# Rotated software pipeline across batches: per-batch interaction buffer, separate dense tile, MLP clipping split between Scalar and Vector, and delayed weight loads

A Trainium2 kernel in raw Bass, reviewed for correctness before it was run.

## The reference

~~~python
import numpy as np
import jax
import jax.numpy as jnp
def _softmax(x, axis=-1):
    return jax.nn.softmax(x, axis=axis)
def _gelu(x):
    return jax.nn.gelu(x, approximate=True)
def _silu(x):
    return jax.nn.silu(x)
def _sigmoid(x):
    return jax.nn.sigmoid(x)
def _layernorm(x, axis=-1, eps=1e-05):
    m = jnp.mean(x, axis=axis, keepdims=True)
    v = jnp.var(x, axis=axis, keepdims=True)
    return (x - m) / jnp.sqrt(v + eps)
def _scatter_add(tgt, idx, src, axis=0):
    return tgt.at[idx].add(src)
def _segment_sum(src, seg, n):
    return jax.ops.segment_sum(src, seg, n)
kernel_name = 'mk_dlrm_tower_d1_rec_r8_db30f1'
def setup_inputs(seed: int=0):
    np.random.seed(seed)
    _w = jnp.asarray
    def _rec_inputs():
        import jax
        import jax.numpy as jnp
        _tk = jax.random.key(seed)
        dense_ctx = jax.random.normal(jax.random.fold_in(_tk, 190), (512, 16), jnp.float32)
        ids = jnp.stack([jax.random.randint(jax.random.fold_in(_tk, 200 + f), (512,), 0, v, jnp.int32) for f, v in enumerate([1000, 1250, 1000, 1000, 1000, 1000, 1000, 12500, 1250, 1250, 1000, 12500, 1250, 1000, 1000, 1250, 1250, 1000, 1250, 1250, 1000, 12500, 1000, 1000, 1250, 1000, 1000, 12500, 1000, 1250, 1000, 1000])], axis=1)
        tbl_0 = 0.05 * jax.random.normal(jax.random.fold_in(_tk, 500 + 0), (1000, 256), jnp.float32)
        tbl_1 = 0.05 * jax.random.normal(jax.random.fold_in(_tk, 500 + 1), (1250, 256), jnp.float32)
        tbl_2 = 0.05 * jax.random.normal(jax.random.fold_in(_tk, 500 + 2), (1000, 256), jnp.float32)
        tbl_3 = 0.05 * jax.random.normal(jax.random.fold_in(_tk, 500 + 3), (1000, 256), jnp.float32)
        tbl_4 = 0.05 * jax.random.normal(jax.random.fold_in(_tk, 500 + 4), (1000, 256), jnp.float32)
        tbl_5 = 0.05 * jax.random.normal(jax.random.fold_in(_tk, 500 + 5), (1000, 256), jnp.float32)
        tbl_6 = 0.05 * jax.random.normal(jax.random.fold_in(_tk, 500 + 6), (1000, 256), jnp.float32)
        tbl_7 = 0.05 * jax.random.normal(jax.random.fold_in(_tk, 500 + 7), (12500, 256), jnp.float32)
        tbl_8 = 0.05 * jax.random.normal(jax.random.fold_in(_tk, 500 + 8), (1250, 256), jnp.float32)
        tbl_9 = 0.05 * jax.random.normal(jax.random.fold_in(_tk, 500 + 9), (1250, 256), jnp.float32)
        tbl_10 = 0.05 * jax.random.normal(jax.random.fold_in(_tk, 500 + 10), (1000, 256), jnp.float32)
        tbl_11 = 0.05 * jax.random.normal(jax.random.fold_in(_tk, 500 + 11), (12500, 256), jnp.float32)
        tbl_12 = 0.05 * jax.random.normal(jax.random.fold_in(_tk, 500 + 12), (1250, 256), jnp.float32)
        tbl_13 = 0.05 * jax.random.normal(jax.random.fold_in(_tk, 500 + 13), (1000, 256), jnp.float32)
        tbl_14 = 0.05 * jax.random.normal(jax.random.fold_in(_tk, 500 + 14), (1000, 256), jnp.float32)
        tbl_15 = 0.05 * jax.random.normal(jax.random.fold_in(_tk, 500 + 15), (1250, 256), jnp.float32)
        tbl_16 = 0.05 * jax.random.normal(jax.random.fold_in(_tk, 500 + 16), (1250, 256), jnp.float32)
        tbl_17 = 0.05 * jax.random.normal(jax.random.fold_in(_tk, 500 + 17), (1000, 256), jnp.float32)
        tbl_18 = 0.05 * jax.random.normal(jax.random.fold_in(_tk, 500 + 18), (1250, 256), jnp.float32)
        tbl_19 = 0.05 * jax.random.normal(jax.random.fold_in(_tk, 500 + 19), (1250, 256), jnp.float32)
        tbl_20 = 0.05 * jax.random.normal(jax.random.fold_in(_tk, 500 + 20), (1000, 256), jnp.float32)
        tbl_21 = 0.05 * jax.random.normal(jax.random.fold_in(_tk, 500 + 21), (12500, 256), jnp.float32)
        tbl_22 = 0.05 * jax.random.normal(jax.random.fold_in(_tk, 500 + 22), (1000, 256), jnp.float32)
        tbl_23 = 0.05 * jax.random.normal(jax.random.fold_in(_tk, 500 + 23), (1000, 256), jnp.float32)
        tbl_24 = 0.05 * jax.random.normal(jax.random.fold_in(_tk, 500 + 24), (1250, 256), jnp.float32)
        tbl_25 = 0.05 * jax.random.normal(jax.random.fold_in(_tk, 500 + 25), (1000, 256), jnp.float32)
        tbl_26 = 0.05 * jax.random.normal(jax.random.fold_in(_tk, 500 + 26), (1000, 256), jnp.float32)
        tbl_27 = 0.05 * jax.random.normal(jax.random.fold_in(_tk, 500 + 27), (12500, 256), jnp.float32)
        tbl_28 = 0.05 * jax.random.normal(jax.random.fold_in(_tk, 500 + 28), (1000, 256), jnp.float32)
        tbl_29 = 0.05 * jax.random.normal(jax.random.fold_in(_tk, 500 + 29), (1250, 256), jnp.float32)
        tbl_30 = 0.05 * jax.random.normal(jax.random.fold_in(_tk, 500 + 30), (1000, 256), jnp.float32)
        tbl_31 = 0.05 * jax.random.normal(jax.random.fold_in(_tk, 500 + 31), (1000, 256), jnp.float32)
        _rk = jax.random.fold_in(_tk, 7)
        W_top1 = 0.0441942 * jax.random.normal(jax.random.fold_in(_tk, 801), (512, 512), jnp.float32)
        W_top2 = 0.0441942 * jax.random.normal(jax.random.fold_in(_tk, 802), (512, 256), jnp.float32)
        W_top3 = 0.0625 * jax.random.normal(jax.random.fold_in(_tk, 803), (256, 1), jnp.float32)
        b_top1 = jnp.zeros((512,), jnp.float32)
        b_top2 = jnp.zeros((256,), jnp.float32)
        return (dense_ctx, ids, tbl_0, tbl_1, tbl_2, tbl_3, tbl_4, tbl_5, tbl_6, tbl_7, tbl_8, tbl_9, tbl_10, tbl_11, tbl_12, tbl_13, tbl_14, tbl_15, tbl_16, tbl_17, tbl_18, tbl_19, tbl_20, tbl_21, tbl_22, tbl_23, tbl_24, tbl_25, tbl_26, tbl_27, tbl_28, tbl_29, tbl_30, tbl_31, W_top1, b_top1, W_top2, b_top2, W_top3)
    dense_ctx, ids, tbl_0, tbl_1, tbl_2, tbl_3, tbl_4, tbl_5, tbl_6, tbl_7, tbl_8, tbl_9, tbl_10, tbl_11, tbl_12, tbl_13, tbl_14, tbl_15, tbl_16, tbl_17, tbl_18, tbl_19, tbl_20, tbl_21, tbl_22, tbl_23, tbl_24, tbl_25, tbl_26, tbl_27, tbl_28, tbl_29, tbl_30, tbl_31, W_top1, b_top1, W_top2, b_top2, W_top3 = _rec_inputs()
    def _L0_rec_setup():
        import jax, jax.numpy as jnp
        import numpy as np
        B, N, D = (1024, 32, 256)
        key = jax.random.key(seed)
        x = jax.random.normal(key, (B, N, D), dtype=jnp.float32)
        return {'x': x}
    _L0_rec_all = _L0_rec_setup()
    _L0_rec_in = {k: v for k, v in _L0_rec_all.items() if k in ()}
    del _L0_rec_all
    return {'dense_ctx': dense_ctx, 'ids': ids, 'tbl_0': tbl_0, 'tbl_1': tbl_1, 'tbl_2': tbl_2, 'tbl_3': tbl_3, 'tbl_4': tbl_4, 'tbl_5': tbl_5, 'tbl_6': tbl_6, 'tbl_7': tbl_7, 'tbl_8': tbl_8, 'tbl_9': tbl_9, 'tbl_10': tbl_10, 'tbl_11': tbl_11, 'tbl_12': tbl_12, 'tbl_13': tbl_13, 'tbl_14': tbl_14, 'tbl_15': tbl_15, 'tbl_16': tbl_16, 'tbl_17': tbl_17, 'tbl_18': tbl_18, 'tbl_19': tbl_19, 'tbl_20': tbl_20, 'tbl_21': tbl_21, 'tbl_22': tbl_22, 'tbl_23': tbl_23, 'tbl_24': tbl_24, 'tbl_25': tbl_25, 'tbl_26': tbl_26, 'tbl_27': tbl_27, 'tbl_28': tbl_28, 'tbl_29': tbl_29, 'tbl_30': tbl_30, 'tbl_31': tbl_31, 'W_top1': W_top1, 'b_top1': b_top1, 'W_top2': W_top2, 'b_top2': b_top2, 'W_top3': W_top3}
def reference(dense_ctx, ids, tbl_0, tbl_1, tbl_2, tbl_3, tbl_4, tbl_5, tbl_6, tbl_7, tbl_8, tbl_9, tbl_10, tbl_11, tbl_12, tbl_13, tbl_14, tbl_15, tbl_16, tbl_17, tbl_18, tbl_19, tbl_20, tbl_21, tbl_22, tbl_23, tbl_24, tbl_25, tbl_26, tbl_27, tbl_28, tbl_29, tbl_30, tbl_31, W_top1, b_top1, W_top2, b_top2, W_top3):
    import jax
    import jax.numpy as jnp
    def _L0_rec_ref(x):
        import jax, jax.numpy as jnp
        import numpy as np
        B, N, D = (1024, 32, 256)
        b, n, d = x.shape
        iu, ju = jnp.triu_indices(n, k=1)
        dots = jnp.einsum('bnd,bmd->bnm', x, x)
        return dots[:, iu, ju]
    e = jnp.stack([tbl_0[ids[:, 0]], tbl_1[ids[:, 1]], tbl_2[ids[:, 2]], tbl_3[ids[:, 3]], tbl_4[ids[:, 4]], tbl_5[ids[:, 5]], tbl_6[ids[:, 6]], tbl_7[ids[:, 7]], tbl_8[ids[:, 8]], tbl_9[ids[:, 9]], tbl_10[ids[:, 10]], tbl_11[ids[:, 11]], tbl_12[ids[:, 12]], tbl_13[ids[:, 13]], tbl_14[ids[:, 14]], tbl_15[ids[:, 15]], tbl_16[ids[:, 16]], tbl_17[ids[:, 17]], tbl_18[ids[:, 18]], tbl_19[ids[:, 19]], tbl_20[ids[:, 20]], tbl_21[ids[:, 21]], tbl_22[ids[:, 22]], tbl_23[ids[:, 23]], tbl_24[ids[:, 24]], tbl_25[ids[:, 25]], tbl_26[ids[:, 26]], tbl_27[ids[:, 27]], tbl_28[ids[:, 28]], tbl_29[ids[:, 29]], tbl_30[ids[:, 30]], tbl_31[ids[:, 31]]], axis=1)
    z = _L0_rec_ref(e)
    z = z.reshape(z.shape[0], -1)
    h = jnp.concatenate([z, dense_ctx], axis=1)
    h = jnp.maximum(h @ W_top1 + b_top1, 0.0)
    h = jnp.maximum(h @ W_top2 + b_top2, 0.0)
    y = h @ W_top3
    return y
_drawn_inputs = setup_inputs
def setup_inputs(seed=0):
    import zlib
    import numpy as np
    out = dict(_drawn_inputs(seed))
    spreads = {'b_top1': (0.0, 0.1), 'b_top2': (0.0, 0.1)}
    factors = {}
    for name, (base, spread) in spreads.items():
        noise = np.random.default_rng([zlib.crc32(name.encode()), seed]).standard_normal(out[name].shape)
        drawn = base * np.exp(spread * noise) if base else spread * noise
        out[name] = jnp.asarray(drawn.astype(out[name].dtype))
    for name, factor in factors.items():
        out[name] = (out[name] * factor).astype(out[name].dtype)
    return out
~~~

## The kernel before

This version passed the check below.

~~~python
import numpy as np
FIELDS = 32
DIM = 256
SAMPLES = 512
DENSE = 16
HIDDEN1 = 512
HIDDEN2 = 256
P = 128
SPG = P // FIELDS
BATCH = 128
BATCHES = SAMPLES // BATCH
GROUPS = BATCH // SPG
QUAD = 4
QUADS = GROUPS // QUAD
HALF = GROUPS // 2
CHUNKS = DIM // P
JO = FIELDS // SPG
M1 = HIDDEN1 // P
M2 = HIDDEN2 // P
def build_program(nc, tables, ids, limits, dense_t, w1_in, b1_in, w2_in, b2_in, w3_in, y_out):
    from contextlib import ExitStack
    import concourse.bass as bass
    import concourse.mybir as mybir
    fp32 = mybir.dt.float32
    int32 = mybir.dt.int32
    ALU = mybir.AluOpType
    ACT = mybir.ActivationFunctionType
    with ExitStack() as ctx:
        def sbuf(name, shape, dtype=fp32):
            return ctx.enter_context(nc.sbuf_tensor(name, shape, dtype))
        def psum(name, shape):
            return ctx.enter_context(nc.psum_tensor(name, shape, fp32))
        def sem(name):
            return ctx.enter_context(nc.semaphore(name))
        ids_sb = sbuf("ids_sb", [P, SAMPLES // SPG], int32)
        limits_sb = sbuf("limits_sb", [P, 2])
        rows = [sbuf(f"rows{h}", [P, HALF], int32) for h in range(2)]
        emb = sbuf("emb", [P, GROUPS, DIM])
        embT = sbuf("embT", [P, 2, CHUNKS, QUAD, P])
        dots = sbuf("dots", [P, JO, SAMPLES])
        ident = sbuf("ident", [P, P])
        w1 = sbuf("w1", [P, JO, HIDDEN1])
        w2 = sbuf("w2", [P, M1, HIDDEN2])
        w3 = sbuf("w3", [P, M2])
        b1 = sbuf("b1", [P, M1])
        b2 = sbuf("b2", [P, M2])
        h1T = sbuf("h1T", [P, M1, BATCH])
        h2T = sbuf("h2T", [P, M2, BATCH])
        y_sb = sbuf("y_sb", [1, SAMPLES])
        embT_ps = [[psum(f"embT_ps{r}{c}", [P, QUAD, P]) for c in range(CHUNKS)] for r in range(2)]
        gram_ps = [psum(f"gram_ps{r}", [P, QUAD, P]) for r in range(2)]
        mlp_ps = [psum(f"mlp_ps{r}", [P, QUAD, P]) for r in range(2)]
        h1_ps = [ps[:, 0, :] for ps in (*mlp_ps, *gram_ps)]
        h2_ps = [ps[:, 0, :] for ps in mlp_ps]
        y_ps = mlp_ps[0][0:1, 0, :]
        ids_here = sem("ids_here")
        limits_here = sem("limits_here")
        dense_here = sem("dense_here")
        w1_here = sem("w1_here")
        w2_here = sem("w2_here")
        small_here = [sem(n) for n in ("w3_here", "b1_here", "b2_here")]
        pad_zeroed = sem("pad_zeroed")
        ident_zeroed = sem("ident_zeroed")
        ident_ready = sem("ident_ready")
        rows_ready = sem("rows_ready")
        half_begun = sem("half_begun")
        emb_here = [sem(f"emb_here{n}") for n in range(QUADS)]
        transposed = sem("transposed")
        embT_dve = sem("embT_dve")
        embT_act = sem("embT_act")
        gram_done = sem("gram_done")
        dots_dve = sem("dots_dve")
        dots_act = sem("dots_act")
        h1_done = sem("h1_done")
        h1_ready = sem("h1_ready")
        h2_done = sem("h2_done")
        h2_ready = sem("h2_ready")
        y_done = sem("y_done")
        y_ready = sem("y_ready")
        stored = sem("stored")
        block = ctx.enter_context(nc.Block())
        ACT_S = (0,)
        DVE_S = (1, 2, 3)
        def spread(copy, k, n, s, q, *args):
            first = 1 if q == 0 else 0
            src = gram_ps[n % 2][FIELDS * s:FIELDS * (s + 1), :,
                                 FIELDS * s + JO * q + first:FIELDS * s + JO * (q + 1)]
            at = BATCH * k + GROUPS * s + QUAD * n
            dst = dots[FIELDS * q:FIELDS * (q + 1), first:JO, bass.ds(at, QUAD)]
            return copy(dst, src.rearrange("i g j -> i j g"), *args)
        @block.sync
        def _(sp):
            sp.dma_start(ids_sb[:, :], ids).then_inc(ids_here, 16)
            sp.dma_start(w1[:, :, :], w1_in).then_inc(w1_here, 16)
            sp.dma_start(w2[:, :, :], w2_in).then_inc(w2_here, 16)
            sp.wait_ge(pad_zeroed, 1)
            sp.dma_start(dots[0:DENSE, 0, :], dense_t).then_inc(dense_here, 16)
            sp.wait_ge(y_ready, BATCHES)
            sp.dma_start(y_out.rearrange("b a -> a b"), y_sb[:, :]).then_inc(stored, 16)
            sp.wait_ge(stored, 16)
        @block.gpsimd
        def _(pool):
            def gathers(k):
                for h in range(2):
                    pool.wait_ge(rows_ready, 2 * k + h + 1)
                    pool.sem_inc(half_begun, 1)
                    for g in range(HALF):
                        slot = h * HALF + g
                        pool.indirect_dma_start(
                            emb[:, slot, :], None, tables,
                            bass.IndirectOffsetOnAxis(rows[h][:, g:g + 1], 0),
                        ).then_inc(emb_here[slot // QUAD], 16)
            pool.wait_ge(ident_zeroed, 1)
            pool.affine_select(out=ident[:, :], in_=ident[:, :], compare_op=ALU.not_equal, fill=1.0,
                               base=0, pattern=[[-1, P]], channel_multiplier=1).then_inc(ident_ready, 1)
            with pool.Fori(0, BATCHES) as k:
                gathers(k)
        @block.scalar
        def _(act):
            act.dma_start(limits_sb[:, :], limits).then_inc(limits_here, 16)
            for s, dst, src in zip(small_here, (w3, b1, b2), (w3_in, b1_in, b2_in)):
                act.dma_start(dst[:, :], src).then_inc(s, 16)
            act.wait_ge(small_here[1], 16)
            act.wait_ge(small_here[2], 16)
            def take_embT(k, n):
                act.wait_ge(transposed, QUADS * k + n + 1)
                act.activation(embT[:, n % 2, 1, :, :], embT_ps[n % 2][1][:, :, :],
                               ACT.Copy).then_inc(embT_act, 1)
            def place_dots(k, n):
                act.wait_ge(gram_done, QUADS * k + n + 1)
                for s in ACT_S:
                    for q in range(SPG):
                        last = spread(act.activation, k, n, s, q, ACT.Copy)
                last.then_inc(dots_act, 1)
            def batch(k):
                take_embT(k, 0)
                for n in range(QUADS):
                    if n + 1 < QUADS:
                        take_embT(k, n + 1)
                    place_dots(k, n)
                for m in range(M1):
                    act.wait_ge(h1_done, M1 * k + m + 1)
                    act.activation(h1T[:, m, :], h1_ps[m], ACT.Relu,
                                   bias=b1[:, m:m + 1]).then_inc(h1_ready, 1)
                for m in range(M2):
                    act.wait_ge(h2_done, M2 * k + m + 1)
                    act.activation(h2T[:, m, :], h2_ps[m], ACT.Relu,
                                   bias=b2[:, m:m + 1]).then_inc(h2_ready, 1)
            with act.Fori(0, BATCHES) as k:
                batch(k)
        @block.vector
        def _(dve):
            dve.memset(ident[:, :], 0.0).then_inc(ident_zeroed, 1)
            dve.memset(dots[0:FIELDS, 0, :], 0.0).then_inc(pad_zeroed, 1)
            dve.wait_ge(ids_here, 16)
            dve.wait_ge(limits_here, 16)
            def stage_rows(k, h):
                dve.tensor_scalar(rows[h][:, :], ids_sb[:, bass.ds(GROUPS * k + HALF * h, HALF)],
                                  limits_sb[:, 0:1], limits_sb[:, 1:2],
                                  ALU.min, ALU.add).then_inc(rows_ready, 1)
            def take_embT(k, n):
                dve.wait_ge(transposed, QUADS * k + n + 1)
                dve.tensor_copy(embT[:, n % 2, 0, :, :], embT_ps[n % 2][0][:, :, :]).then_inc(embT_dve, 1)
            def place_dots(k, n):
                dve.wait_ge(gram_done, QUADS * k + n + 1)
                for s in DVE_S:
                    for q in range(SPG):
                        last = spread(dve.tensor_copy, k, n, s, q)
                last.then_inc(dots_dve, 1)
            def batch(k, more):
                take_embT(k, 0)
                for n in range(QUADS):
                    if n + 1 < QUADS:
                        take_embT(k, n + 1)
                    if more and n + 1 == HALF // QUAD:
                        stage_rows(k + 1, 0)
                    if more and n + 1 == QUADS - 1:
                        stage_rows(k + 1, 1)
                    place_dots(k, n)
                dve.wait_ge(y_done, k + 1)
                dve.tensor_copy(y_sb[0:1, bass.ds(BATCH * k, BATCH)], y_ps).then_inc(y_ready, 1)
            stage_rows(0, 0)
            stage_rows(0, 1)
            with dve.Fori(0, BATCHES - 1) as k:
                batch(k, more=True)
            batch(BATCHES - 1, more=False)
        @block.tensor
        def _(pe):
            def transposes(k, n):
                pe.wait_ge(emb_here[n], 16 * QUAD * (k + 1))
                if n >= 2:
                    pe.wait_ge(embT_dve, QUADS * k + n - 1)
                    pe.wait_ge(embT_act, QUADS * k + n - 1)
                for c in range(CHUNKS):
                    for g in range(QUAD):
                        last = pe.transpose(embT_ps[n % 2][c][:, g, :],
                                            emb[:, QUAD * n + g, P * c:P * (c + 1)], ident[:, :])
                last.then_inc(transposed, 1)
            def gram(k, n):
                pe.wait_ge(embT_dve, QUADS * k + n + 1)
                pe.wait_ge(embT_act, QUADS * k + n + 1)
                if n >= 2:
                    pe.wait_ge(dots_dve, QUADS * k + n - 1)
                    pe.wait_ge(dots_act, QUADS * k + n - 1)
                for g in range(QUAD):
                    for c in range(CHUNKS):
                        e = embT[:, n % 2, c, g, :]
                        last = pe.matmul(gram_ps[n % 2][:, g, :], e, e,
                                         start=(c == 0), stop=(c == CHUNKS - 1))
                last.then_inc(gram_done, 1)
            def perceptron(k):
                pe.wait_ge(dots_dve, QUADS * (k + 1))
                pe.wait_ge(dots_act, QUADS * (k + 1))
                for m in range(M1):
                    for j in range(JO):
                        last = pe.matmul(h1_ps[m], w1[:, j, P * m:P * (m + 1)],
                                         dots[:, j, bass.ds(BATCH * k, BATCH)],
                                         start=(j == 0), stop=(j == JO - 1))
                    last.then_inc(h1_done, 1)
                for m in range(M2):
                    for c in range(M1):
                        if m == 0:
                            pe.wait_ge(h1_ready, M1 * k + c + 1)
                        last = pe.matmul(h2_ps[m], w2[:, c, P * m:P * (m + 1)], h1T[:, c, :],
                                         start=(c == 0), stop=(c == M1 - 1))
                    last.then_inc(h2_done, 1)
                for c in range(M2):
                    pe.wait_ge(h2_ready, M2 * k + c + 1)
                    last = pe.matmul(y_ps, w3[:, c:c + 1], h2T[:, c, :],
                                     start=(c == 0), stop=(c == M2 - 1))
                last.then_inc(y_done, 1)
            def batch(k):
                transposes(k, 0)
                for n in range(QUADS):
                    if n + 1 < QUADS:
                        transposes(k, n + 1)
                    gram(k, n)
                perceptron(k)
            pe.wait_ge(ident_ready, 1)
            pe.wait_ge(w1_here, 16)
            pe.wait_ge(w2_here, 16)
            pe.wait_ge(small_here[0], 16)
            pe.wait_ge(dense_here, 16)
            with pe.Fori(0, BATCHES) as k:
                batch(k)
def kernel(**inputs):
    import concourse.bacc as bacc
    from concourse import mybir
    from concourse.bass_utils import run_bass_kernel_spmd
    a = {name: np.asarray(value) for name, value in inputs.items()}
    tables = [a[f"tbl_{f}"] for f in range(FIELDS)]
    heights = np.array([t.shape[0] for t in tables])
    limits = np.stack([np.tile(heights - 1, SPG), np.tile(np.cumsum(heights) - heights, SPG)], axis=1)
    ids = a["ids"].reshape(BATCHES, SPG, GROUPS, FIELDS).transpose(1, 3, 0, 2).reshape(P, SAMPLES // SPG)
    w1 = np.zeros((SPG, FIELDS, JO, HIDDEN1), a["W_top1"].dtype)
    first, second = np.triu_indices(FIELDS, 1)
    w1[second // JO, first, second % JO] = a["W_top1"][:len(first)]
    w1[0, :DENSE, 0] = a["W_top1"][len(first):]
    def by_partition(x):
        return x.reshape(-1, P, x.shape[-1]).transpose(1, 0, 2)
    arrays = {
        "tables": np.concatenate(tables, axis=0),
        "ids": ids,
        "limits": limits.astype(np.float32),
        "dense_t": a["dense_ctx"].T,
        "w1": w1.reshape(P, JO, HIDDEN1),
        "b1": a["b_top1"].reshape(M1, P).T,
        "w2": by_partition(a["W_top2"]),
        "b2": a["b_top2"].reshape(M2, P).T,
        "w3": a["W_top3"].reshape(M2, P).T,
    }
    arrays = {name: np.ascontiguousarray(x) for name, x in arrays.items()}
    nc = bacc.Bacc("TRN2", target_bir_lowering=False, num_devices=1)
    t = {name: nc.dram_tensor(f"in_{name}", x.shape, mybir.dt.from_np(x.dtype), kind="ExternalInput").ap()
         for name, x in arrays.items()}
    y = nc.dram_tensor("y", (SAMPLES, 1), mybir.dt.float32, kind="ExternalOutput").ap()
    build_program(nc, t["tables"], t["ids"], t["limits"], t["dense_t"], t["w1"], t["b1"], t["w2"],
                  t["b2"], t["w3"], y)
    r = run_bass_kernel_spmd(nc, [{f"in_{name}": x for name, x in arrays.items()}], core_ids=[0])
    return r.results[0]["y"]
~~~

## The change

The change overlaps one batch's perceptron with the start of the next batch: the first two quads of batch k+1 are transposed and evacuated around layer 1 of batch k. The interaction buffer `dots` shrinks to one batch, samples are renumbered so each quad covers 16 consecutive samples, and the dense features move to their own tile that is copied in once per batch. Bias and ReLU work is split between the Scalar and Vector engines with separate semaphores. The large weight loads wait for the first gathers, so the embedding rows arrive first.

~~~diff
--- before.py
+++ after.py
@@ -14,8 +14,9 @@
 QUADS = GROUPS // QUAD
 HALF = GROUPS // 2
 CHUNKS = DIM // P
 JO = FIELDS // SPG
+QUAD_SAMPLES = QUAD * SPG
 M1 = HIDDEN1 // P
 M2 = HIDDEN2 // P
 def build_program(nc, tables, ids, limits, dense_t, w1_in, b1_in, w2_in, b2_in, w3_in, y_out):
     from contextlib import ExitStack
@@ -36,9 +37,10 @@
         limits_sb = sbuf("limits_sb", [P, 2])
         rows = [sbuf(f"rows{h}", [P, HALF], int32) for h in range(2)]
         emb = sbuf("emb", [P, GROUPS, DIM])
         embT = sbuf("embT", [P, 2, CHUNKS, QUAD, P])
-        dots = sbuf("dots", [P, JO, SAMPLES])
+        dots = sbuf("dots", [P, JO, BATCH])
+        dense = sbuf("dense", [FIELDS, SAMPLES])
         ident = sbuf("ident", [P, P])
         w1 = sbuf("w1", [P, JO, HIDDEN1])
         w2 = sbuf("w2", [P, M1, HIDDEN2])
         w3 = sbuf("w3", [P, M2])
@@ -71,31 +73,35 @@
         gram_done = sem("gram_done")
         dots_dve = sem("dots_dve")
         dots_act = sem("dots_act")
         h1_done = sem("h1_done")
-        h1_ready = sem("h1_ready")
+        h1_act = sem("h1_act")
+        h1_dve = sem("h1_dve")
         h2_done = sem("h2_done")
-        h2_ready = sem("h2_ready")
+        h2_act = sem("h2_act")
+        h2_dve = sem("h2_dve")
         y_done = sem("y_done")
         y_ready = sem("y_ready")
         stored = sem("stored")
         block = ctx.enter_context(nc.Block())
         ACT_S = (0,)
         DVE_S = (1, 2, 3)
-        def spread(copy, k, n, s, q, *args):
+        def spread(copy, n, s, q, *args):
             first = 1 if q == 0 else 0
             src = gram_ps[n % 2][FIELDS * s:FIELDS * (s + 1), :,
                                  FIELDS * s + JO * q + first:FIELDS * s + JO * (q + 1)]
-            at = BATCH * k + GROUPS * s + QUAD * n
-            dst = dots[FIELDS * q:FIELDS * (q + 1), first:JO, bass.ds(at, QUAD)]
+            at = QUAD_SAMPLES * n + QUAD * s
+            dst = dots[FIELDS * q:FIELDS * (q + 1), first:JO, at:at + QUAD]
             return copy(dst, src.rearrange("i g j -> i j g"), *args)
         @block.sync
         def _(sp):
             sp.dma_start(ids_sb[:, :], ids).then_inc(ids_here, 16)
-            sp.dma_start(w1[:, :, :], w1_in).then_inc(w1_here, 16)
+            sp.wait_ge(emb_here[0], 16 * QUAD)
+            for j in range(JO):
+                sp.dma_start(w1[:, j, :], w1_in[:, j, :]).then_inc(w1_here, 16)
             sp.dma_start(w2[:, :, :], w2_in).then_inc(w2_here, 16)
             sp.wait_ge(pad_zeroed, 1)
-            sp.dma_start(dots[0:DENSE, 0, :], dense_t).then_inc(dense_here, 16)
+            sp.dma_start(dense[0:DENSE, :], dense_t).then_inc(dense_here, 16)
             sp.wait_ge(y_ready, BATCHES)
             sp.dma_start(y_out.rearrange("b a -> a b"), y_sb[:, :]).then_inc(stored, 16)
             sp.wait_ge(stored, 16)
         @block.gpsimd
@@ -129,30 +135,43 @@
             def place_dots(k, n):
                 act.wait_ge(gram_done, QUADS * k + n + 1)
                 for s in ACT_S:
                     for q in range(SPG):
-                        last = spread(act.activation, k, n, s, q, ACT.Copy)
+                        last = spread(act.activation, n, s, q, ACT.Copy)
                 last.then_inc(dots_act, 1)
-            def batch(k):
-                take_embT(k, 0)
-                for n in range(QUADS):
-                    if n + 1 < QUADS:
-                        take_embT(k, n + 1)
-                    place_dots(k, n)
-                for m in range(M1):
+            def clip_h1(k):
+                for m in range(0, M1, 2):
                     act.wait_ge(h1_done, M1 * k + m + 1)
                     act.activation(h1T[:, m, :], h1_ps[m], ACT.Relu,
-                                   bias=b1[:, m:m + 1]).then_inc(h1_ready, 1)
-                for m in range(M2):
-                    act.wait_ge(h2_done, M2 * k + m + 1)
-                    act.activation(h2T[:, m, :], h2_ps[m], ACT.Relu,
-                                   bias=b2[:, m:m + 1]).then_inc(h2_ready, 1)
-            with act.Fori(0, BATCHES) as k:
-                batch(k)
+                                   bias=b1[:, m:m + 1]).then_inc(h1_act, 1)
+            def finish(k):
+                act.wait_ge(h2_done, M2 * k + 1)
+                act.activation(h2T[:, 0, :], h2_ps[0], ACT.Relu, bias=b2[:, 0:1]).then_inc(h2_act, 1)
+                act.wait_ge(y_done, k + 1)
+                act.activation(y_sb[0:1, bass.ds(BATCH * k, BATCH)], y_ps,
+                               ACT.Copy).then_inc(y_ready, 1)
+            take_embT(0, 0)
+            take_embT(0, 1)
+            with act.Fori(0, BATCHES - 1) as k:
+                for n in range(QUADS):
+                    place_dots(k, n)
+                    if n + 2 < QUADS:
+                        take_embT(k, n + 2)
+                take_embT(k + 1, 0)
+                clip_h1(k)
+                take_embT(k + 1, 1)
+                finish(k)
+            k = BATCHES - 1
+            for n in range(QUADS):
+                place_dots(k, n)
+                if n + 2 < QUADS:
+                    take_embT(k, n + 2)
+            clip_h1(k)
+            finish(k)
         @block.vector
         def _(dve):
             dve.memset(ident[:, :], 0.0).then_inc(ident_zeroed, 1)
-            dve.memset(dots[0:FIELDS, 0, :], 0.0).then_inc(pad_zeroed, 1)
+            dve.memset(dense[:, :], 0.0).then_inc(pad_zeroed, 1)
             dve.wait_ge(ids_here, 16)
             dve.wait_ge(limits_here, 16)
             def stage_rows(k, h):
                 dve.tensor_scalar(rows[h][:, :], ids_sb[:, bass.ds(GROUPS * k + HALF * h, HALF)],
@@ -162,29 +181,50 @@
                 dve.wait_ge(transposed, QUADS * k + n + 1)
                 dve.tensor_copy(embT[:, n % 2, 0, :, :], embT_ps[n % 2][0][:, :, :]).then_inc(embT_dve, 1)
             def place_dots(k, n):
                 dve.wait_ge(gram_done, QUADS * k + n + 1)
+                if n == 0:
+                    dve.tensor_copy(dots[0:FIELDS, 0, :], dense[:, bass.ds(BATCH * k, BATCH)])
                 for s in DVE_S:
                     for q in range(SPG):
-                        last = spread(dve.tensor_copy, k, n, s, q)
+                        last = spread(dve.tensor_copy, n, s, q)
                 last.then_inc(dots_dve, 1)
-            def batch(k, more):
-                take_embT(k, 0)
-                for n in range(QUADS):
-                    if n + 1 < QUADS:
-                        take_embT(k, n + 1)
-                    if more and n + 1 == HALF // QUAD:
-                        stage_rows(k + 1, 0)
-                    if more and n + 1 == QUADS - 1:
-                        stage_rows(k + 1, 1)
-                    place_dots(k, n)
-                dve.wait_ge(y_done, k + 1)
-                dve.tensor_copy(y_sb[0:1, bass.ds(BATCH * k, BATCH)], y_ps).then_inc(y_ready, 1)
+            def clip_h1(k):
+                for m in range(1, M1, 2):
+                    dve.wait_ge(h1_done, M1 * k + m + 1)
+                    dve.tensor_scalar(h1T[:, m, :], h1_ps[m], b1[:, m:m + 1], 0.0,
+                                      ALU.add, ALU.max).then_inc(h1_dve, 1)
+            def finish(k):
+                dve.wait_ge(h2_done, M2 * k + 2)
+                dve.tensor_scalar(h2T[:, 1, :], h2_ps[1], b2[:, 1:2], 0.0,
+                                  ALU.add, ALU.max).then_inc(h2_dve, 1)
             stage_rows(0, 0)
             stage_rows(0, 1)
+            dve.wait_ge(small_here[1], 16)
+            dve.wait_ge(small_here[2], 16)
+            dve.wait_ge(dense_here, 16)
+            take_embT(0, 0)
+            take_embT(0, 1)
             with dve.Fori(0, BATCHES - 1) as k:
-                batch(k, more=True)
-            batch(BATCHES - 1, more=False)
+                for n in range(QUADS):
+                    place_dots(k, n)
+                    if n + 2 < QUADS:
+                        take_embT(k, n + 2)
+                        if n + 2 == HALF // QUAD:
+                            stage_rows(k + 1, 0)
+                        if n + 2 == QUADS - 1:
+                            stage_rows(k + 1, 1)
+                take_embT(k + 1, 0)
+                clip_h1(k)
+                take_embT(k + 1, 1)
+                finish(k)
+            k = BATCHES - 1
+            for n in range(QUADS):
+                place_dots(k, n)
+                if n + 2 < QUADS:
+                    take_embT(k, n + 2)
+            clip_h1(k)
+            finish(k)
         @block.tensor
         def _(pe):
             def transposes(k, n):
                 pe.wait_ge(emb_here[n], 16 * QUAD * (k + 1))
@@ -207,52 +247,60 @@
                         e = embT[:, n % 2, c, g, :]
                         last = pe.matmul(gram_ps[n % 2][:, g, :], e, e,
                                          start=(c == 0), stop=(c == CHUNKS - 1))
                 last.then_inc(gram_done, 1)
-            def perceptron(k):
+            def layer1(k):
                 pe.wait_ge(dots_dve, QUADS * (k + 1))
                 pe.wait_ge(dots_act, QUADS * (k + 1))
                 for m in range(M1):
                     for j in range(JO):
-                        last = pe.matmul(h1_ps[m], w1[:, j, P * m:P * (m + 1)],
-                                         dots[:, j, bass.ds(BATCH * k, BATCH)],
+                        last = pe.matmul(h1_ps[m], w1[:, j, P * m:P * (m + 1)], dots[:, j, :],
                                          start=(j == 0), stop=(j == JO - 1))
                     last.then_inc(h1_done, 1)
+            def layers23(k):
                 for m in range(M2):
                     for c in range(M1):
                         if m == 0:
-                            pe.wait_ge(h1_ready, M1 * k + c + 1)
+                            pe.wait_ge((h1_act, h1_dve)[c % 2], M1 // 2 * k + c // 2 + 1)
                         last = pe.matmul(h2_ps[m], w2[:, c, P * m:P * (m + 1)], h1T[:, c, :],
                                          start=(c == 0), stop=(c == M1 - 1))
                     last.then_inc(h2_done, 1)
-                for c in range(M2):
-                    pe.wait_ge(h2_ready, M2 * k + c + 1)
+                for c, ready in enumerate((h2_act, h2_dve)):
+                    pe.wait_ge(ready, k + 1)
                     last = pe.matmul(y_ps, w3[:, c:c + 1], h2T[:, c, :],
                                      start=(c == 0), stop=(c == M2 - 1))
                 last.then_inc(y_done, 1)
-            def batch(k):
-                transposes(k, 0)
+            pe.wait_ge(ident_ready, 1)
+            transposes(0, 0)
+            transposes(0, 1)
+            with pe.Fori(0, BATCHES - 1) as k:
                 for n in range(QUADS):
-                    if n + 1 < QUADS:
-                        transposes(k, n + 1)
                     gram(k, n)
-                perceptron(k)
-            pe.wait_ge(ident_ready, 1)
-            pe.wait_ge(w1_here, 16)
-            pe.wait_ge(w2_here, 16)
-            pe.wait_ge(small_here[0], 16)
-            pe.wait_ge(dense_here, 16)
-            with pe.Fori(0, BATCHES) as k:
-                batch(k)
+                    if n + 2 < QUADS:
+                        transposes(k, n + 2)
+                transposes(k + 1, 0)
+                pe.wait_ge(w1_here, 16 * JO)
+                pe.wait_ge(w2_here, 16)
+                pe.wait_ge(small_here[0], 16)
+                layer1(k)
+                transposes(k + 1, 1)
+                layers23(k)
+            k = BATCHES - 1
+            for n in range(QUADS):
+                gram(k, n)
+                if n + 2 < QUADS:
+                    transposes(k, n + 2)
+            layer1(k)
+            layers23(k)
 def kernel(**inputs):
     import concourse.bacc as bacc
     from concourse import mybir
     from concourse.bass_utils import run_bass_kernel_spmd
     a = {name: np.asarray(value) for name, value in inputs.items()}
     tables = [a[f"tbl_{f}"] for f in range(FIELDS)]
     heights = np.array([t.shape[0] for t in tables])
     limits = np.stack([np.tile(heights - 1, SPG), np.tile(np.cumsum(heights) - heights, SPG)], axis=1)
-    ids = a["ids"].reshape(BATCHES, SPG, GROUPS, FIELDS).transpose(1, 3, 0, 2).reshape(P, SAMPLES // SPG)
+    ids = a["ids"].reshape(BATCHES * QUADS, SPG, QUAD, FIELDS).transpose(1, 3, 0, 2).reshape(P, -1)
     w1 = np.zeros((SPG, FIELDS, JO, HIDDEN1), a["W_top1"].dtype)
     first, second = np.triu_indices(FIELDS, 1)
     w1[second // JO, first, second % JO] = a["W_top1"][:len(first)]
     w1[0, :DENSE, 0] = a["W_top1"][len(first):]
~~~

## The check

The check is the build for the chip, then a run in the instruction-level simulator with its race detector on. The run must end, and the outputs must be finite and agree with the reference within bounds. The ways it can end:

A. it passes
B. a data race: two accesses to the same memory (SBUF, PSUM or DRAM) that nothing orders, a PSUM bank conflict among them
C. a semaphore race: a wait that different increments can meet, or an increment or clear that is not ordered with a wait and can change what the wait sees
D. deadlock or hang: instructions wait on each other for ever, whether the build finds the cycle, the simulator stops, or the run times out
E. NaN or inf turns up in an output or on the way
F. wrong values: finite, but they differ from the reference by more than the check allows
G. a read of memory that was never written or still holds another tile's data, or an access out of bounds
H. the build refuses the kernel: no space, an operand or instruction that the hardware rules do not allow, or a check of the builder such as low-precision accumulation
I. the chip stops the program with an error

## The review, before the run

**`dots`, now reused every batch.** This is the largest new hazard. The readers are the `layer1(k)` matmuls. The writers for batch k+1 are both `place_dots(k+1, n)` and the dense copy. Each follows `wait_ge(gram_done, QUADS * k + n + 1)`, and `gram(k+1, 0)` comes after `layer1(k)` in PE order. The dense copy sits after that wait too, so the WAR is closed. In the other direction, `layer1` waits for `dots_dve` and `dots_act` at 8(k+1). The dense copy precedes the Vector increment in program order.

**Coverage of `dots`.** `at = 16n + 4s` with width 4 covers all 128 columns. Quadrant q=0 skips j=0, which the dense copy fills on partitions 0–31. The two writes are disjoint, including against Scalar's s=0 block. No element is left unwritten.

**Layout.** With the new reshape, `ids_sb[32s+f, 32k+4n+g]` holds sample 128k+16n+4s+g. The spread target column is 16n+4s+g, the dense slice starts at 128k, and `y_sb` starts at 128k. All agree in natural order.

**`embT` (SBUF).** `take_embT(k, n+2)` follows `place_dots(k, n)`, which waited for `gram(k, n)`, the previous reader of that half. `take_embT(k+1, 0)` and `(k+1, 1)` follow `place_dots(k, 7)`, so `gram(k, 6)` and `gram(k, 7)` are done.

**`embT_ps`.** For n>=2 there is an explicit wait. `transposes(k+1, 0)` and `(k+1, 1)` have none, but `gram(k, 6)` and `gram(k, 7)` already waited for `embT_*` at 8k+7 and 8k+8.

**MLP banks.**
- `mlp_ps[0]` carries h1[0], h2[0] and y. h2[0] starts after `h1_act` >= 2k+1, and y starts after `h2_act` >= k+1.
- The next `layer1` waits for `dots_act`, which Scalar raises only after `finish(k)` read `y_ps`.
- `mlp_ps[1]` carries h1[1] and h2[1]. It is protected by `h1_dve` and then by `dots_dve`.
- The gram banks used for h1[2] and h1[3] are released because `layers23` waits for both clip semaphores at 2k+2 before `gram(k+1, 0)`.
- Scalar clips even m and Vector odd m, each in its own bank, so no two engines meet in one bank and quadrant.

**`h1T` and `h2T`.** The writers wait for `h1_done` or `h2_done` of batch k. PE raises these after the previous batch's reads.

**Counts.** `embT_*` totals 2 + 3·8 + 6 = 32. `dots_*` totals 32, `h1_act` and `h1_dve` 8 each, `h2_act` and `h2_dve` 4 each, and `y_ready` 4. `w1_here` gets 8·16 = 128, and the wait is `16 * JO` = 128. `rows_ready` reaches 8.

**Gathers.** `stage_rows(k+1, 0)` runs after `take_embT(k, 4)`. Transposes 0–4 are then finished, so `rows[0]` and slots 0–15 are free. `stage_rows(k+1, 1)` runs after `take_embT(k, 7)`, when everything is free.

**Deadlock.** The new start chain is SP waiting on `emb_here[0]`, then w1, w2 and dense, then Vector's `wait_ge(dense_here, 16)`. Vector stages both row halves before that wait and raises `pad_zeroed` at the top, so the chain has no cycle. In the loop tail, PE runs T(k+1,0), layer1, T(k+1,1), layers23. Vector and Scalar consume in the same order. The gathers for k+1 are staged long before.

**Dense tile.** The memset precedes the DMA through `pad_zeroed`, and the DMA precedes the Vector read through `dense_here`. Rows 16–31 stay zero, so no NaN reaches the zero weights.

**Biases on Vector.** Vector waits for `small_here[1]` and `small_here[2]` before its first clip. Add then max with 0.0 equals bias plus ReLU.

**Space.** SBUF use is about 70 KiB per partition. PSUM still has eight one-bank tensors.

**Least trusted place.** `sp.wait_ge(emb_here[0], 16 * QUAD)` adds a second waiter on a semaphore that later climbs to 256. Batch-1 increments need `rows_ready` = 3, which follows PE's own wait for 64. Only the four batch-0 gathers can therefore raise it to 64, and the later increments do not change what the wait means.

Chances: A 0.89, B 0.03, C 0.03, D 0.015, E 0.005, F 0.01, G 0.005, H 0.01, I 0.005.

Forecast: A.

## The result

The version passed the check.

## An earlier try

An earlier version of this change gave wrong values:

~~~text
output 0 (512, 1): relative error 1.000e+00 (under 2e-2 is asked for); farthest at (29, 0): 0.0 for 0.27910441160202026
~~~

From that version to this one:

~~~diff
--- before.py
+++ after.py
@@ -1,92 +1,328 @@
 import numpy as np
-import concourse.bass as bass
-from concourse import mybir
-from contextlib import ExitStack
-fp32=mybir.dt.float32; i32=mybir.dt.int32
-ACT=mybir.ActivationFunctionType
-def build(nc, tbl, idx, out):
+FIELDS = 32
+DIM = 256
+SAMPLES = 512
+DENSE = 16
+HIDDEN1 = 512
+HIDDEN2 = 256
+P = 128
+SPG = P // FIELDS
+BATCH = 128
+BATCHES = SAMPLES // BATCH
+GROUPS = BATCH // SPG
+QUAD = 4
+QUADS = GROUPS // QUAD
+HALF = GROUPS // 2
+CHUNKS = DIM // P
+JO = FIELDS // SPG
+QUAD_SAMPLES = QUAD * SPG
+M1 = HIDDEN1 // P
+M2 = HIDDEN2 // P
+def build_program(nc, tables, ids, limits, dense_t, w1_in, b1_in, w2_in, b2_in, w3_in, y_out):
+    from contextlib import ExitStack
+    import concourse.bass as bass
+    import concourse.mybir as mybir
+    fp32 = mybir.dt.float32
+    int32 = mybir.dt.int32
+    ALU = mybir.AluOpType
+    ACT = mybir.ActivationFunctionType
     with ExitStack() as ctx:
-        sb=lambda n,s,d=fp32: ctx.enter_context(nc.sbuf_tensor(n,s,d))
-        ix=sb("ix",[128,128],i32)
-        X=sb("X",[128,32,256])
-        idn=sb("idn",[128,128])
-        XT=sb("XT",[128,2,4,128]); K1=sb('K1',[128,1,128]);K2=sb('K2',[128,1,128]);J=sb('J',[128,8,128]); J2=sb('J2',[128,8,128])
-        P=[ctx.enter_context(nc.psum_tensor(f"P{i}",[128,512],fp32)) for i in range(8)]
-        s_i=ctx.enter_context(nc.semaphore("s_i"))
-        s_g=ctx.enter_context(nc.semaphore("s_g"))
-        s_m=ctx.enter_context(nc.semaphore("s_m"))
-        s_t=ctx.enter_context(nc.semaphore("s_t"))
-        s_o=ctx.enter_context(nc.semaphore("s_o"))
-        s_v=ctx.enter_context(nc.semaphore("s_v"))
-        o=sb("o",[1,512])
-        block=ctx.enter_context(nc.Block())
+        def sbuf(name, shape, dtype=fp32):
+            return ctx.enter_context(nc.sbuf_tensor(name, shape, dtype))
+        def psum(name, shape):
+            return ctx.enter_context(nc.psum_tensor(name, shape, fp32))
+        def sem(name):
+            return ctx.enter_context(nc.semaphore(name))
+        ids_sb = sbuf("ids_sb", [P, SAMPLES // SPG], int32)
+        limits_sb = sbuf("limits_sb", [P, 2])
+        rows = [sbuf(f"rows{h}", [P, HALF], int32) for h in range(2)]
+        emb = sbuf("emb", [P, GROUPS, DIM])
+        embT = sbuf("embT", [P, 2, CHUNKS, QUAD, P])
+        dots = sbuf("dots", [P, JO, BATCH])
+        dense = sbuf("dense", [FIELDS, SAMPLES])
+        ident = sbuf("ident", [P, P])
+        w1 = sbuf("w1", [P, JO, HIDDEN1])
+        w2 = sbuf("w2", [P, M1, HIDDEN2])
+        w3 = sbuf("w3", [P, M2])
+        b1 = sbuf("b1", [P, M1])
+        b2 = sbuf("b2", [P, M2])
+        h1T = sbuf("h1T", [P, M1, BATCH])
+        h2T = sbuf("h2T", [P, M2, BATCH])
+        y_sb = sbuf("y_sb", [1, SAMPLES])
+        embT_ps = [[psum(f"embT_ps{r}{c}", [P, QUAD, P]) for c in range(CHUNKS)] for r in range(2)]
+        gram_ps = [psum(f"gram_ps{r}", [P, QUAD, P]) for r in range(2)]
+        mlp_ps = [psum(f"mlp_ps{r}", [P, QUAD, P]) for r in range(2)]
+        h1_ps = [ps[:, 0, :] for ps in (*mlp_ps, *gram_ps)]
+        h2_ps = [ps[:, 0, :] for ps in mlp_ps]
+        y_ps = mlp_ps[0][0:1, 0, :]
+        ids_here = sem("ids_here")
+        limits_here = sem("limits_here")
+        dense_here = sem("dense_here")
+        w1_here = sem("w1_here")
+        w2_here = sem("w2_here")
+        small_here = [sem(n) for n in ("w3_here", "b1_here", "b2_here")]
+        pad_zeroed = sem("pad_zeroed")
+        ident_zeroed = sem("ident_zeroed")
+        ident_ready = sem("ident_ready")
+        rows_ready = sem("rows_ready")
+        half_begun = sem("half_begun")
+        emb_here = [sem(f"emb_here{n}") for n in range(QUADS)]
+        transposed = sem("transposed")
+        embT_dve = sem("embT_dve")
+        embT_act = sem("embT_act")
+        gram_done = sem("gram_done")
+        dots_dve = sem("dots_dve")
+        dots_act = sem("dots_act")
+        h1_done = sem("h1_done")
+        h1_act = sem("h1_act")
+        h1_dve = sem("h1_dve")
+        h2_done = sem("h2_done")
+        h2_act = sem("h2_act")
+        h2_dve = sem("h2_dve")
+        y_done = sem("y_done")
+        y_ready = sem("y_ready")
+        stored = sem("stored")
+        block = ctx.enter_context(nc.Block())
+        ACT_S = (0,)
+        DVE_S = (1, 2, 3)
+        def spread(copy, n, s, q, *args):
+            first = 1 if q == 0 else 0
+            src = gram_ps[n % 2][FIELDS * s:FIELDS * (s + 1), :,
+                                 FIELDS * s + JO * q + first:FIELDS * s + JO * (q + 1)]
+            at = QUAD_SAMPLES * n + QUAD * s
+            dst = dots[FIELDS * q:FIELDS * (q + 1), first:JO, at:at + QUAD]
+            return copy(dst, src.rearrange("i g j -> i j g"), *args)
         @block.sync
-        def _(e):
-            e.dma_start(ix[:,:],idx).then_inc(s_i,16)
-            e.wait_ge(s_g,16*32)
-            e.wait_ge(s_m,1)
-            e.wait_ge(s_t,1)
-            e.dma_start(out.rearrange("(a b) c -> a (b c)",a=1),o[:,:]).then_inc(s_o,16)
-            e.wait_ge(s_o,16)
+        def _(sp):
+            sp.dma_start(ids_sb[:, :], ids).then_inc(ids_here, 16)
+            sp.wait_ge(emb_here[0], 16 * QUAD)
+            for j in range(JO):
+                sp.dma_start(w1[:, j, :], w1_in[:, j, :]).then_inc(w1_here, 16)
+            sp.dma_start(w2[:, :, :], w2_in).then_inc(w2_here, 16)
+            sp.wait_ge(pad_zeroed, 1)
+            sp.dma_start(dense[0:DENSE, :], dense_t).then_inc(dense_here, 16)
+            sp.wait_ge(y_ready, BATCHES)
+            sp.dma_start(y_out.rearrange("b a -> a b"), y_sb[:, :]).then_inc(stored, 16)
+            sp.wait_ge(stored, 16)
         @block.gpsimd
-        def _(e):
-            e.wait_ge(s_i,16)
-            e.wait_ge(s_m,2)
-            e.affine_select(out=idn[:,:],in_=idn[:,:],compare_op=mybir.AluOpType.not_equal,fill=1.0,base=0,pattern=[[-1,128]],channel_multiplier=1).then_inc(s_m,1)
-            for g in range(32):
-                e.indirect_dma_start(X[:,g,:],None,tbl,bass.IndirectOffsetOnAxis(ix[:,g:g+1],0)).then_inc(s_g,16)
+        def _(pool):
+            def gathers(k):
+                for h in range(2):
+                    pool.wait_ge(rows_ready, 2 * k + h + 1)
+                    pool.sem_inc(half_begun, 1)
+                    for g in range(HALF):
+                        slot = h * HALF + g
+                        pool.indirect_dma_start(
+                            emb[:, slot, :], None, tables,
+                            bass.IndirectOffsetOnAxis(rows[h][:, g:g + 1], 0),
+                        ).then_inc(emb_here[slot // QUAD], 16)
+            pool.wait_ge(ident_zeroed, 1)
+            pool.affine_select(out=ident[:, :], in_=ident[:, :], compare_op=ALU.not_equal, fill=1.0,
+                               base=0, pattern=[[-1, P]], channel_multiplier=1).then_inc(ident_ready, 1)
+            with pool.Fori(0, BATCHES) as k:
+                gathers(k)
+        @block.scalar
+        def _(act):
+            act.dma_start(limits_sb[:, :], limits).then_inc(limits_here, 16)
+            for s, dst, src in zip(small_here, (w3, b1, b2), (w3_in, b1_in, b2_in)):
+                act.dma_start(dst[:, :], src).then_inc(s, 16)
+            act.wait_ge(small_here[1], 16)
+            act.wait_ge(small_here[2], 16)
+            def take_embT(k, n):
+                act.wait_ge(transposed, QUADS * k + n + 1)
+                act.activation(embT[:, n % 2, 1, :, :], embT_ps[n % 2][1][:, :, :],
+                               ACT.Copy).then_inc(embT_act, 1)
+            def place_dots(k, n):
+                act.wait_ge(gram_done, QUADS * k + n + 1)
+                for s in ACT_S:
+                    for q in range(SPG):
+                        last = spread(act.activation, n, s, q, ACT.Copy)
+                last.then_inc(dots_act, 1)
+            def clip_h1(k):
+                for m in range(0, M1, 2):
+                    act.wait_ge(h1_done, M1 * k + m + 1)
+                    act.activation(h1T[:, m, :], h1_ps[m], ACT.Relu,
+                                   bias=b1[:, m:m + 1]).then_inc(h1_act, 1)
+            def finish(k):
+                act.wait_ge(h2_done, M2 * k + 1)
+                act.activation(h2T[:, 0, :], h2_ps[0], ACT.Relu, bias=b2[:, 0:1]).then_inc(h2_act, 1)
+                act.wait_ge(y_done, k + 1)
+                act.activation(y_sb[0:1, bass.ds(BATCH * k, BATCH)], y_ps,
+                               ACT.Copy).then_inc(y_ready, 1)
+            take_embT(0, 0)
+            take_embT(0, 1)
+            with act.Fori(0, BATCHES - 1) as k:
+                for n in range(QUADS):
+                    place_dots(k, n)
+                    if n + 2 < QUADS:
+                        take_embT(k, n + 2)
+                take_embT(k + 1, 0)
+                clip_h1(k)
+                take_embT(k + 1, 1)
+                finish(k)
+            k = BATCHES - 1
+            for n in range(QUADS):
+                place_dots(k, n)
+                if n + 2 < QUADS:
+                    take_embT(k, n + 2)
+            clip_h1(k)
+            finish(k)
         @block.vector
-        def _(e):
-            e.memset(o[:,:],0.0).then_inc(s_m,1)
-            e.memset(idn[:,:],0.0).then_inc(s_m,1)
-            e.wait_ge(s_m,3)
-            e.memset(XT[:,:,:,:],0.5).then_inc(s_v,1)
-            e.wait_ge(s_t,2)
-            for n in (32,):
-              for k in range(8):
-                e.tensor_copy(J[0:32,k,n//128*32:n//128*32+n-(n//128*32)],P[1][0:32,0:n])
-            e.tensor_copy(K1[:,0,:].rearrange('p (a b)->p a b',a=1),P[2][:,0:128].rearrange("p (a b)->p a b",a=1)).then_inc(s_v,1)
-            e.wait_ge(s_v,2)
-        @block.scalar
-        def _(e):
-            e.wait_ge(s_t,3)
-            e.wait_ge(s_v,2)
-            for n in (32,):
-              for k in range(8):
-                e.activation(J2[0:32,k,n//128*32:n//128*32+n-(n//128*32)],P[1][0:32,0:n],ACT.Copy)
-            e.activation(K2[:,0,:].rearrange('p (a b)->p a b',a=1),P[2][:,0:128].rearrange("p (a b)->p a b",a=1),ACT.Copy).then_inc(s_t,1)
-            e.wait_ge(s_t,4)
+        def _(dve):
+            dve.memset(ident[:, :], 0.0).then_inc(ident_zeroed, 1)
+            dve.memset(dense[:, :], 0.0).then_inc(pad_zeroed, 1)
+            dve.wait_ge(ids_here, 16)
+            dve.wait_ge(limits_here, 16)
+            def stage_rows(k, h):
+                dve.tensor_scalar(rows[h][:, :], ids_sb[:, bass.ds(GROUPS * k + HALF * h, HALF)],
+                                  limits_sb[:, 0:1], limits_sb[:, 1:2],
+                                  ALU.min, ALU.add).then_inc(rows_ready, 1)
+            def take_embT(k, n):
+                dve.wait_ge(transposed, QUADS * k + n + 1)
+                dve.tensor_copy(embT[:, n % 2, 0, :, :], embT_ps[n % 2][0][:, :, :]).then_inc(embT_dve, 1)
+            def place_dots(k, n):
+                dve.wait_ge(gram_done, QUADS * k + n + 1)
+                if n == 0:
+                    dve.tensor_copy(dots[0:FIELDS, 0, :], dense[:, bass.ds(BATCH * k, BATCH)])
+                for s in DVE_S:
+                    for q in range(SPG):
+                        last = spread(dve.tensor_copy, n, s, q)
+                last.then_inc(dots_dve, 1)
+            def clip_h1(k):
+                for m in range(1, M1, 2):
+                    dve.wait_ge(h1_done, M1 * k + m + 1)
+                    dve.tensor_scalar(h1T[:, m, :], h1_ps[m], b1[:, m:m + 1], 0.0,
+                                      ALU.add, ALU.max).then_inc(h1_dve, 1)
+            def finish(k):
+                dve.wait_ge(h2_done, M2 * k + 2)
+                dve.tensor_scalar(h2T[:, 1, :], h2_ps[1], b2[:, 1:2], 0.0,
+                                  ALU.add, ALU.max).then_inc(h2_dve, 1)
+            stage_rows(0, 0)
+            stage_rows(0, 1)
+            dve.wait_ge(small_here[1], 16)
+            dve.wait_ge(small_here[2], 16)
+            dve.wait_ge(dense_here, 16)
+            take_embT(0, 0)
+            take_embT(0, 1)
+            with dve.Fori(0, BATCHES - 1) as k:
+                for n in range(QUADS):
+                    place_dots(k, n)
+                    if n + 2 < QUADS:
+                        take_embT(k, n + 2)
+                        if n + 2 == HALF // QUAD:
+                            stage_rows(k + 1, 0)
+                        if n + 2 == QUADS - 1:
+                            stage_rows(k + 1, 1)
+                take_embT(k + 1, 0)
+                clip_h1(k)
+                take_embT(k + 1, 1)
+                finish(k)
+            k = BATCHES - 1
+            for n in range(QUADS):
+                place_dots(k, n)
+                if n + 2 < QUADS:
+                    take_embT(k, n + 2)
+            clip_h1(k)
+            finish(k)
         @block.tensor
-        def _(e):
-            e.wait_ge(s_v,1)
-            for r in range(4):
-              for c in range(4):
-                e.transpose(P[0][:,128*c:128*c+128],XT[:,0,c,:],idn[:,:])
-            for c in range(4):
-                e.matmul(P[1][:,128*c:128*c+128],XT[:,0,c,:],XT[:,1,c,:],start=True,stop=True)
-            for c in range(4):
-                e.matmul(P[2][:,:],XT[:,0,c,:],XT[:,1,:,:],start=True,stop=True)
-            e.matmul(P[7][:,:],XT[:,0,c,:],XT[:,1,:,:],start=True,stop=True).then_inc(s_t,1)
-            e.wait_ge(s_t,1)
-            for r in range(6):
-              for c in range(4):
-                m=e.matmul(P[3][32*c:32*c+32,:],XT[:,0,c,0:32],XT[:,1,:,:],start=r==0,stop=r==5)
-            m.then_inc(s_t,1)
-            e.wait_ge(s_t,2)
-            for r in range(40):
-              for k in range(4):
-                for c in range(4):
-                  m=e.matmul(P[4][32*c:32*c+32,32*k:32*k+32],XT[:,0,c,0:32],XT[:,1,c,0:32],start=True,stop=True)
-            m.then_inc(s_t,1)
+        def _(pe):
+            def transposes(k, n):
+                pe.wait_ge(emb_here[n], 16 * QUAD * (k + 1))
+                if n >= 2:
+                    pe.wait_ge(embT_dve, QUADS * k + n - 1)
+                    pe.wait_ge(embT_act, QUADS * k + n - 1)
+                for c in range(CHUNKS):
+                    for g in range(QUAD):
+                        last = pe.transpose(embT_ps[n % 2][c][:, g, :],
+                                            emb[:, QUAD * n + g, P * c:P * (c + 1)], ident[:, :])
+                last.then_inc(transposed, 1)
+            def gram(k, n):
+                pe.wait_ge(embT_dve, QUADS * k + n + 1)
+                pe.wait_ge(embT_act, QUADS * k + n + 1)
+                if n >= 2:
+                    pe.wait_ge(dots_dve, QUADS * k + n - 1)
+                    pe.wait_ge(dots_act, QUADS * k + n - 1)
+                for g in range(QUAD):
+                    for c in range(CHUNKS):
+                        e = embT[:, n % 2, c, g, :]
+                        last = pe.matmul(gram_ps[n % 2][:, g, :], e, e,
+                                         start=(c == 0), stop=(c == CHUNKS - 1))
+                last.then_inc(gram_done, 1)
+            def layer1(k):
+                pe.wait_ge(dots_dve, QUADS * (k + 1))
+                pe.wait_ge(dots_act, QUADS * (k + 1))
+                for m in range(M1):
+                    for j in range(JO):
+                        last = pe.matmul(h1_ps[m], w1[:, j, P * m:P * (m + 1)], dots[:, j, :],
+                                         start=(j == 0), stop=(j == JO - 1))
+                    last.then_inc(h1_done, 1)
+            def layers23(k):
+                for m in range(M2):
+                    for c in range(M1):
+                        if m == 0:
+                            pe.wait_ge((h1_act, h1_dve)[c % 2], M1 // 2 * k + c // 2 + 1)
+                        last = pe.matmul(h2_ps[m], w2[:, c, P * m:P * (m + 1)], h1T[:, c, :],
+                                         start=(c == 0), stop=(c == M1 - 1))
+                    last.then_inc(h2_done, 1)
+                for c, ready in enumerate((h2_act, h2_dve)):
+                    pe.wait_ge(ready, k + 1)
+                    last = pe.matmul(y_ps, w3[:, c:c + 1], h2T[:, c, :],
+                                     start=(c == 0), stop=(c == M2 - 1))
+                last.then_inc(y_done, 1)
+            pe.wait_ge(ident_ready, 1)
+            transposes(0, 0)
+            transposes(0, 1)
+            with pe.Fori(0, BATCHES - 1) as k:
+                for n in range(QUADS):
+                    gram(k, n)
+                    if n + 2 < QUADS:
+                        transposes(k, n + 2)
+                transposes(k + 1, 0)
+                pe.wait_ge(w1_here, 16 * JO)
+                pe.wait_ge(w2_here, 16)
+                pe.wait_ge(small_here[0], 16)
+                layer1(k)
+                transposes(k + 1, 1)
+                layers23(k)
+            k = BATCHES - 1
+            for n in range(QUADS):
+                gram(k, n)
+                if n + 2 < QUADS:
+                    transposes(k, n + 2)
+            layer1(k)
+            layers23(k)
 def kernel(**inputs):
-    import concourse.bacc as _bacc
-    from concourse.bass_utils import run_bass_kernel_spmd as _run
-    nc=_bacc.Bacc("TRN2",target_bir_lowering=False,num_devices=1)
-    tbl=np.concatenate([np.asarray(inputs[f"tbl_{f}"]) for f in range(32)],axis=0)
-    idx=np.ascontiguousarray(np.asarray(inputs["ids"]).reshape(128,128).T)
-    t=nc.dram_tensor("tbl",tbl.shape,fp32,kind="ExternalInput").ap()
-    i=nc.dram_tensor("idx",idx.shape,i32,kind="ExternalInput").ap()
-    o=nc.dram_tensor("out",(512,1),fp32,kind="ExternalOutput").ap()
-    build(nc,t,i,o)
-    r=_run(nc,[{"tbl":tbl,"idx":idx}],core_ids=[0])
-    return r.results[0]["out"]
+    import concourse.bacc as bacc
+    from concourse import mybir
+    from concourse.bass_utils import run_bass_kernel_spmd
+    a = {name: np.asarray(value) for name, value in inputs.items()}
+    tables = [a[f"tbl_{f}"] for f in range(FIELDS)]
+    heights = np.array([t.shape[0] for t in tables])
+    limits = np.stack([np.tile(heights - 1, SPG), np.tile(np.cumsum(heights) - heights, SPG)], axis=1)
+    ids = a["ids"].reshape(BATCHES * QUADS, SPG, QUAD, FIELDS).transpose(1, 3, 0, 2).reshape(P, -1)
+    w1 = np.zeros((SPG, FIELDS, JO, HIDDEN1), a["W_top1"].dtype)
+    first, second = np.triu_indices(FIELDS, 1)
+    w1[second // JO, first, second % JO] = a["W_top1"][:len(first)]
+    w1[0, :DENSE, 0] = a["W_top1"][len(first):]
+    def by_partition(x):
+        return x.reshape(-1, P, x.shape[-1]).transpose(1, 0, 2)
+    arrays = {
+        "tables": np.concatenate(tables, axis=0),
+        "ids": ids,
+        "limits": limits.astype(np.float32),
+        "dense_t": a["dense_ctx"].T,
+        "w1": w1.reshape(P, JO, HIDDEN1),
+        "b1": a["b_top1"].reshape(M1, P).T,
+        "w2": by_partition(a["W_top2"]),
+        "b2": a["b_top2"].reshape(M2, P).T,
+        "w3": a["W_top3"].reshape(M2, P).T,
+    }
+    arrays = {name: np.ascontiguousarray(x) for name, x in arrays.items()}
+    nc = bacc.Bacc("TRN2", target_bir_lowering=False, num_devices=1)
+    t = {name: nc.dram_tensor(f"in_{name}", x.shape, mybir.dt.from_np(x.dtype), kind="ExternalInput").ap()
+         for name, x in arrays.items()}
+    y = nc.dram_tensor("y", (SAMPLES, 1), mybir.dt.float32, kind="ExternalOutput").ap()
+    build_program(nc, t["tables"], t["ids"], t["limits"], t["dense_t"], t["w1"], t["b1"], t["w2"],
+                  t["b2"], t["w3"], y)
+    r = run_bass_kernel_spmd(nc, [{f"in_{name}": x for name, x in arrays.items()}], core_ids=[0])
+    return r.results[0]["y"]
~~~

## Why

The version passed the build and the simulator run with its race detector on. The reasons below are read from the code. No run with a wait removed is shown, so every slip named here is not run.

**Reuse of `dots`.** The tile now holds one batch, so batch k+1 overwrites what `layer1(k)` read.
- Both writers first pass `wait_ge(gram_done, QUADS * k + n + 1)`. On PE, `gram(k+1, 0)` stands after `layer1(k)` and `layers23(k)`.
- A second order exists. Vector's `clip_h1(k)` waits for `h1_done` at 4k+4, which follows the last layer 1 matmul. Scalar's `finish(k)` waits for `h2_done` and `y_done`, which come later still.
- In the other direction, `layer1(k)` waits for `dots_dve` and `dots_act` at `QUADS * (k + 1)`. The dense copy precedes Vector's increments for that batch.

**Sample order.** The target column is now `QUAD_SAMPLES * n + QUAD * s`, that is 16n+4s, where it was 32s+4n within a batch. The host reshape changed with it. Row 32s+f, column 32k+4n+g of `ids_sb` now holds sample 128k+16n+4s+g. Keeping the old reshape would have paired dot products with other samples' dense features and permuted the output, which gives wrong values without any race.

**PSUM banks shared with the perceptron.**
- `h1_ps[2]` and `h1_ps[3]` are the gram banks. `gram(k+1, 0)` and `gram(k+1, 1)` have no wait on `dots_*`, because that wait needs `n >= 2`.
- They are covered by `layers23(k)`, which waits at `M1 // 2 * k + c // 2 + 1`. That is 2k+2 on `h1_act` for c=2 and 2k+2 on `h1_dve` for c=3.
- `mlp_ps[0]` is next written by `layer1(k+1)`, after `dots_act`. Scalar raises that count only after it has read `y_ps` in `finish(k)`. `mlp_ps[1]` has the same protection through `dots_dve`.

**Transposes moved ahead.** `transposes(k+1, 0)` and `transposes(k+1, 1)` carry no explicit wait on `embT_*`. `gram(k, 6)` and `gram(k, 7)` have already waited for 8k+7 and 8k+8. Vector and Scalar refill `embT` for batch k+1 only after `place_dots(k, 7)`.

**Gather buffers.** `stage_rows(k+1, 0)` follows `take_embT(k, 4)`, when five transposes of the batch are done and slots 0–15 are free. `stage_rows(k+1, 1)` follows `take_embT(k, 7)`.

**Start-up.** In code order, SP waits on `emb_here[0]` before it issues the dense load, and Vector stages both row halves before `dve.wait_ge(dense_here, 16)`. With that wait above `stage_rows(0, 0)`, three engines would wait on each other for ever. Vector would wait for SP's dense load, SP for the gathers, and Pool for `rows_ready`, which Vector raises only after its wait.

**Weights.** Eight loads share `w1_here`, and PE waits for `16 * JO` = 128, the full total. A wait for 16, as before the change, could be met by the increments of different loads, and by itself would not show that all slices had landed.

**The earlier try** does not bear on any of this. It is a different program whose output tile `o` is only written by `e.memset(o[:,:],0.0)` and then stored, which explains 0.0 at (29, 0) and a relative error of 1.000e+00.

The evidence does not settle which single waits are indispensable, and no timing is shown.

## On a chip

In `place_dots`, Scalar reads quadrant 0 of a gram bank while Vector reads quadrants 1–3 of the same bank. The Trainium skill page "PSUM — Partial Sum Buffer" reports that different quadrants of one bank ran clean on trn2, so the code stays within the measured rule. This kernel's behaviour on a chip, its speed included, is not run.

## The review in hindsight

The forecast was right. The deciding step was taking each buffer without a local wait and finding the wait that covers it elsewhere. The best case is "`layers23` waits for both clip semaphores at 2k+2 before `gram(k+1, 0)`". The line `if n >= 2:` skips the wait exactly where the perceptron has just used the gram banks, so an earlier PE wait had to be found.

The layout check with sample 128k+16n+4s+g closed the quiet risk, since neither waits nor a race detector would expose a permutation.

The place named as least trusted, the second waiter on `emb_here[0]`, was closed by the review's own argument. Batch-1 gathers need `rows_ready` = 3, which follows PE's wait for 64.

The review gave the `dots` reuse one order, through `gram_done`. The clip and finish waits give a second, which it did not mention. It also did not discuss the two engines reading one gram bank in `place_dots`, an arrangement the change leaves as it was. Neither affects the verdict.

## What to carry to other kernels

When a loop is rotated so that the next trip starts early, list every buffer whose first uses in a trip carry no wait, and find the earlier wait on the same engine that covers each one. When a tile shrinks from the whole run to one trip, check that the new writers follow the old readers, and recompute the index map on both the host and the device side. When one load is split into several on one semaphore, wait for the full total, because the Trainium skill's page "DMA: Bandwidth & Descriptors" states that an intermediate value does not tell which bytes have landed.
